# A change to a kernel

A Trainium2 kernel in raw Bass. Each change is traced through the code before it is run; then its result is given, and at the end why.

## The inputs

The reference program's inputs, by name, type and shape:

~~~text
x: float32 [32, 128, 1024]
ctx_4096: float32 [32, 128, 1024]
L0_xattn_Wq: float32 [64, 128]
L0_xattn_bq: float32 [64]
L0_xattn_Wk: float32 [64, 128]
L0_xattn_bk: float32 [64]
L0_xattn_Wv: float32 [128, 128]
L0_xattn_bv: float32 [128]
L0_ffn_weight: float32 [1024, 1024]
L0_ffn_bias: float32 [1024]
L0_ffn_gate_w: float32 [8, 1024]
L0_ffn_in_channel_scale: float32 [8, 1024]
L0_ffn_out_channel_scale: float32 [8, 1024]
L1_xattn_Wq: float32 [1024, 1024]
L1_xattn_bq: float32 [1024]
L1_xattn_Wk: float32 [1024, 1024]
L1_xattn_bk: float32 [1024]
L1_ffn_A: float32 [8, 16, 1024]
L1_ffn_B: float32 [8, 1024, 16]
L1_ffn_Wr: float32 [8, 1024]
L1_ffn_br: float32 [8]
~~~

## The kernel

This version passes the check below. Parts that the changes do not touch are left out, as marked.

~~~python
from contextlib import ExitStack
import concourse.bass as bass
from concourse import mybir
F32 = mybir.dt.float32
F32R = mybir.dt.float32r
ALU = mybir.AluOpType
ACT = mybir.ActivationFunctionType
AX_X = mybir.AxisListType.X
P = 128
HALF = 512
EPS = 1e-5
class Steps:
    def __init__(self, sem, per):
        self.sem, self.per = sem, per
    def begin(self, b):
        self.base, self.n = b * self.per, 0
# ... lines 17 to 20 left out
    def end(self):
        assert self.n == self.per, (self.n, self.per)
def build(nc, x, ctx_, wq0, bq0, wk0, bk0, wv0, bv0, w_ffn, b_ffn, gate, ics, ocs,
          wq1, bq1, wk1, bk1, a1, b1, wr1, br1, out):
    NB, S, D = x.shape
    DQK = wq0.shape[0]
# ... lines 27 to 29 left out
    T = D // P
# ... lines 31 to 34 left out
    with top:
# ... lines 36 to 39 left out
        ident = sb("ident", [P, P])
        ones = sb("ones", [P, T])
        minus_half = sb("minus_half", [P, 1])
        wqT = sb("wqT", [P, P])
        wkT = sb("wkT", [P, P])
        wvT = sb("wvT", [P, P])
        bq_col = sb("bq_col", [P, 1])
        bk_col = sb("bk_col", [P, 1])
# ... lines 48 to 51 left out
        ocs3 = sb("ocs3", [96, D], F32R)
# ... lines 53 to 60 left out
        with ExitStack() as tmp:
# ... lines 62 to 87 left out
            with nc.Block() as block:
                @block.sync
                def _(sp):
# ... lines 91 to 100 left out
                    ):
                        sp.dma_start(dst, src).then_inc(small_in, 16)
                        n_small += 1
                    assert n_small == 14
                    sp.dma_start(a_nat[:, :], a1.rearrange("h r d -> (h r) d")).then_inc(low_in, 16)
                    for h in range(E):
                        sp.dma_start(b_nat[:, :, h, :], b1[h].rearrange("(t p) r -> p t r", p=P)).then_inc(low_in, 16)
                    sp.wait_ge(zeroed, 2)
                    for k in range(3):
                        sp.dma_start(ics_f[32 * k:32 * k + E, :], ics).then_inc(scales_in, 16)
                        sp.dma_start(ocs_f[32 * k:32 * k + E, :], ocs).then_inc(scales_in, 16)
                    sp.dma_start(wf_nat[:, :, :], w_ffn.rearrange("(t p) h -> p t h", p=P)).then_inc(ffn_in, 16)
                @block.gpsimd
                def _(pool):
                    nc.gpsimd.memset(ident[:, :], 0.0).then_inc(ident_made, 1)
# ... lines 116 to 133 left out
                def _(dve):
# ... lines 135 to 138 left out
                    nc.vector.tensor_copy(ocs3[:, :], ocs_f[:, :]).then_inc(split, 1)
                    dve.wait_ge(split, 2)
                    for hi, full in ((ics3, query_bias), (ocs3, ocs_f)):
                        nc.vector.tensor_tensor(hi[64:96, :], full[64:96, :], hi[64:96, :].bitcast(F32), ALU.subtract).then_inc(split, 1)
# ... lines 143 to 171 left out
                def _(pe):
                    pe.wait_ge(ident_made, 2)
                    pe.wait_ge(small_in, 14 * 16)
                    for n, (kind, i) in enumerate(groups):
# ... lines 176 to 204 left out
                        elif kind == "m":
# ... lines 206 to 211 left out
                        elif kind == "rows":
                            for t in range(T):
                                last = nc.tensor.matmul(s[:, :], bq1_col[:, t:t + 1].to_broadcast([P, P]),
                                                        wk_nat[:, t, i * HALF:(i + 1) * HALF], start=t == 0, stop=t == T - 1)
                        else:
# ... lines 217 to 220 left out
                            for t in range(T):
                                last = nc.tensor.matmul(s[:, T:T + 1], bq1_col[:, t:t + 1].to_broadcast([P, P]),
                                                        bk1_col[:, t:t + 1], start=t == 0, stop=t == T - 1)
                        last.then_inc(filled, 1)
        c_in = sb("c_in", [P, D])
        xn = sb("xn", [P, D])
        v_hi = sb("v_hi", [P, T, P], F32R)
        v_lo = sb("v_lo", [P, T, P], F32R)
        q_hl = sb("q_hl", [P, D], F32R)
        q_hm = sb("q_hm", [DQK + 1, D], F32R)
        k_hh = sb("k_hh", [P, D], F32R)
        k_l1 = sb("k_l1", [DQK + 1, D], F32R)
        cT = sb("cT", [P, T, P])
        neg_max = sb("neg_max", [P, DQK + T])
# ... lines 235 to 237 left out
        p_sum = sb("p_sum", [P, D])
# ... lines 239 to 241 left out
        den_inv = sb("den_inv", [P, T])
        den_rows = sb("den_rows", [P, D])
        res = sb("res", [P, D])
        xn_c = sb("xn_c", [P, D])
        xnT = sb("xnT", [P, T, P])
        y_hi = sb("y_hi", [P, T, P], F32R)
        y_lo = sb("y_lo", [P, T, P], F32R)
# ... lines 249 to 265 left out
        route3T = sb("route3T", [96, P], F32R)
# ... lines 267 to 275 left out
        scores = [psum(f"scores{i}", [P, D]) for i in range(2)]
        acc = psum("acc", [P, D])
        shared = [psum(f"shared{i}", [P, HALF]) for i in range(2)]
        const_made = sem("const_made")
        c_loaded = sem("c_loaded")
        xn_loaded = sem("xn_loaded")
# ... lines 282 to 287 left out
        cT_done = sem("cT_done")
        q_done = sem("q_done")
        k_done = sem("k_done")
        v_done = sem("v_done")
        maxscores_done = sem("maxscores_done")
        kw_done = sem("kw_done")
# ... lines 294 to 296 left out
        den_done = sem("den_done")
        den_turned = sem("den_turned")
        kwT_done = sem("kwT_done")
        xnT_done = [None] + [sem(f"xnT_done{i}") for i in (1, 2, 3)]
        route_done = sem("route_done")
        routeT_done = sem("routeT_done")
        iscale_done = sem("iscale_done")
        oscale_done = sem("oscale_done")
        ffn_done = sem("ffn_done")
# ... lines 306 to 311 left out
        cT_a_ready = sem("cT_a_ready")
        cT_b_ready = sem("cT_b_ready")
        k_hi_ready = sem("k_hi_ready")
        q_hi_ready = sem("q_hi_ready")
        q_ready = sem("q_ready")
        k_ready = sem("k_ready")
        v_hi_ready = sem("v_hi_ready")
        v_ready = sem("v_ready")
        row_max = sem("row_max")
        kw_ready = sem("kw_ready")
        max_ready = sem("max_ready")
        exp_ready = sem("exp_ready")
        p_hi_ready = sem("p_hi_ready")
        p_lo_ready = sem("p_lo_ready")
        p_summed = sem("p_summed")
        den_inv_ready = sem("den_inv_ready")
        den_rows_ready = sem("den_rows_ready")
        x1_ready = sem("x1_ready")
        kwT_ready = sem("kwT_ready")
# ... lines 331 to 338 left out
        y_ready = sem("y_ready")
        y_hi_ready = sem("y_hi_ready")
        y_lo_ready = sem("y_lo_ready")
# ... lines 342 to 350 left out
        lowT_ready = sem("lowT_ready")
        out_ready = sem("out_ready")
        dve_prepare = Steps(sem("dve_prepare"), 2)
# ... lines 354 to 357 left out
        def half(h):
            return slice(h * HALF, (h + 1) * HALF)
        def tile4(buf, h):
            return buf[:, 4 * h:4 * h + 4, :].rearrange("p t c -> p (t c)")
        def nth(per, b, n):
            if isinstance(b, int):
                return max(0, per * min(b, NB - 1) + n)
            return b * per + n
# ... lines 366 to 372 left out
        with nc.Block() as block:
            @block.sync
            def _(sp):
                def body(k, prepare, attend, chain):
                    b, a, c = k, k - 1, k - 2
                    if prepare:
                        sp.wait_ge(k_done, nth(2, b - 1, 2))
                        sp.dma_start(c_in[:, :], ctx_[b]).then_inc(c_loaded, 16)
                        sp.wait_ge(v_done, nth(2, b - 1, 2))
                        sp.dma_start(xn[:, :], x[b]).then_inc(xn_loaded, 16)
                    if attend:
                        sp.wait_ge(normed[1], nth(1, a - 1, 1))
                        sp.wait_ge(biased, nth(1, a - 1, 1))
                        sp.dma_start(x1[:, :], x[a]).then_inc(x1_loaded, 16)
                    if chain:
                        sp.wait_ge(att_done, nth(2, c - 1, 2))
                        sp.dma_start(c_val[:, :], ctx_[c]).then_inc(val_loaded, 16)
                        sp.wait_ge(out_ready, nth(2, c, 2))
                        sp.dma_start(out[c], result[:, :]).then_inc(stored, 16)
                iterations(sp, body)
                sp.wait_ge(stored, 16 * NB)
            @block.gpsimd
            def _(pool):
                def norm_scale(i, b):
                    pool.wait_ge(var_ready[i], nth(1, b, 1))
                    pool.wait_ge(normed[i], nth(1, b - 1, 1))
                    pool_norm[i].begin(b)
                    pool_norm[i].chain(pool, nc.gpsimd.tensor_tensor(rstd[i][:, :], var_eps[i][:, :], minus_half[:, :], ALU.pow))
                    nc.gpsimd.tensor_tensor(shift[i][:, :], neg_mean[i][:, :], rstd[i][:, :], ALU.mult).then_inc(shift_ready[i], 1)
                    pool_norm[i].end()
                def body(k, prepare, attend, chain):
                    b, a, c = k, k - 1, k - 2
                    if chain:
                        pool.wait_ge(x1_ready, nth(2, c, 2))
                        pool.wait_ge(out_ready, nth(2, c - 1, 2))
                        nc.gpsimd.tensor_tensor(res[:, :], x1[:, :], bias_rows[:, :], ALU.add).then_inc(biased, 1)
                    if prepare:
                        norm_scale(0, b)
                    for s in range(T):
                        if attend and s >= 1:
                            pool.wait_ge(exp_ready, nth(8, a, s + 1))
                            if s == 1:
                                pool.wait_ge(den_done, nth(1, a - 1, 1))
                                nc.gpsimd.tensor_tensor(p_sum[:, :], prob[0][:, :], prob[1][:, :], ALU.add).then_inc(p_summed, 1)
                            else:
                                pool.wait_ge(p_summed, nth(7, a, s - 1))
                                nc.gpsimd.tensor_tensor(p_sum[:, :], p_sum[:, :], prob[s % 2][:, :], ALU.add).then_inc(p_summed, 1)
# ... lines 420 to 423 left out
                    if attend:
# ... lines 425 to 427 left out
            def _(act):
                def normalize(i, b, to, src):
                    act.wait_ge(shift_ready[i], nth(1, b, 1))
                    nc.scalar.activation(to[:, :], src[:, :], ACT.Identity, bias=shift[i][:, :],
                                         scale=rstd[i][:, :]).then_inc(normed[i], 1)
                def transposed_half(i, c):
                    act.wait_ge(xnT_done[i], nth(2, c, 1))
                    nc.scalar.activation(tile4(xnT, 0), shared[0][:, :], ACT.Identity).then_inc(xnT_a_ready[i], 1)
                def body(k, prepare, attend, chain):
                    b, a, c = k, k - 1, k - 2
                    if chain:
                        act.wait_ge(xnT_done[3], nth(2, c - 1, 2))
                        normalize(1, c, xn_c, x1)
                        act.wait_ge(low_done, nth(1, c - 1, 1))
                        transposed_half(1, c)
                    if attend:
                        act.wait_ge(kw_done, nth(2, a, 1))
                        act.wait_ge(kwT_done, nth(2, a - 1, 2))
                        nc.scalar.activation(kw[:, half(0)], acc[:, half(0)], ACT.Identity).then_inc(kw_ready, 1)
                    if prepare:
                        normalize(0, b, xn, xn)
                    if chain:
                        act.wait_ge(r_max_ready, nth(1, c, 1))
                        nc.scalar.activation(r_exp[0][:, :], shared[0][:, 0:E], ACT.Exp, bias=r_max[0][:, :],
                                             accum_out=r_sum[0][:, :]).then_inc(r_exp_ready, 1)
                        act.wait_ge(routeT_done, nth(1, c, 1))
                        act.wait_ge(oscale_done, nth(2, c - 1, 2))
                        nc.scalar.activation(route3T[:, :], shared[1][0:96, 0:P], ACT.Identity).then_inc(routeT_ready, 1)
                        for h in range(2):
                            act.wait_ge(y_ready, nth(2, c, h + 1))
                            act.wait_ge(ffn_done, nth(2, c - 1, 2))
                            nc.scalar.activation(tile4(y_hi, h), tile4(xnT, h), ACT.Identity).then_inc(y_hi_ready, 1)
                    if attend:
                        act.wait_ge(kw_done, nth(2, a, 2))
                        nc.scalar.activation(kw[:, half(1)], acc[:, half(1)], ACT.Identity).then_inc(kw_ready, 1)
                    if chain:
                        for h in range(2):
                            act.wait_ge(oscale_done, nth(2, c, h + 1))
                            act.wait_ge(x2_ready, nth(2, c - 1, 2))
                            nc.scalar.activation(oscale[:, half(h)], shared[h][:, :], ACT.Identity).then_inc(oscale_ready, 1)
                    if attend:
                        for h in range(2):
                            act.wait_ge(max_turned, nth(2, a, h + 1))
                            nc.scalar.activation(q_hm[DQK:DQK + 1, half(h)], scores[0][DQK:DQK + 1, half(h)],
                                                 ACT.Identity).then_inc(max_ready, 1)
                    for s in range(T):
                        if attend:
                            act.wait_ge(scores_done, nth(8, a, s + 1))
                            act.wait_ge(p_lo_ready, nth(8, a, s - 1))
                            act.wait_ge(p_summed, nth(7, a, (-1, 0, 1)[s] if s < 3 else s - 2))
                            nc.scalar.activation(prob[s % 2][:, :], scores[s % 2][:, :], ACT.Exp).then_inc(exp_ready, 1)
                        if chain and s == 3:
                            act.wait_ge(xnT_done[1], nth(2, c, 2))
                            normalize(2, c, xn_c, res)
                        if chain and s == 5:
                            act.wait_ge(y_lo_ready, nth(2, c, 2))
                            transposed_half(2, c)
                        if chain and s == 6:
                            act_chain.begin(c)
                            act.wait_ge(s_max_ready, nth(1, c, 1))
                            act_chain.chain(act, nc.scalar.activation(r_bias[:, :], r_max[1][:, :], ACT.Identity, scale=SCALE1))
                            act_chain.end()
                            act.wait_ge(attnT_done, nth(1, c - 1, 1))
                            nc.scalar.activation(attn[:, :], shared[0][:, 0:P], ACT.Exp, bias=r_bias[:, :], scale=SCALE1,
                                                 accum_out=r_sum[1][:, :]).then_inc(attn_ready, 1)
                        if chain and s == 7:
                            act.wait_ge(attnT_done, nth(1, c, 1))
                            act.wait_ge(att_done, nth(2, c - 1, 2))
                            nc.scalar.activation(attnT[:, :], shared[1][:, 0:P], ACT.Identity).then_inc(attnT_ready, 1)
                    if prepare:
                        for h in range(2):
                            act.wait_ge(q_done, nth(2, b, h + 1))
# ... lines 500 to 523 stand in the diff
                            act.wait_ge(pv_done, nth(8, b - 1, 8))
                            nc.scalar.activation(tile4(v_hi, h), scores[0][:, half(h)], ACT.Identity).then_inc(v_hi_ready, 1)
                    if chain:
# ... lines 527 to 537 stand in the diff
                nc.vector.memset(k_l1[DQK:DQK + 1, :].bitcast(F32), 1.0).then_inc(const_made, 1)
                nc.vector.memset(neg_max[:, :], 0.0).then_inc(const_made, 1)
                nc.vector.memset(route3[:, :].bitcast(F32), 0.0).then_inc(const_made, 1)
                dve.wait_ge(const_made, 3)
                def statistics(steps, i, b, src):
                    dve.wait_ge(shift_ready[i], nth(1, b - 1, 1))
                    nc.vector.bn_stats(stat[i][:, 0:6], src[:, half(0)])
                    steps.chain(dve, nc.vector.bn_stats(stat[i][:, 6:12], src[:, half(1)]))
                    nc.vector.memset(var_eps[i][:, :], EPS)
                    steps.chain(dve, nc.vector.bn_aggr(mean_var[i][:, :], stat[i][:, :]))
                    nc.vector.tensor_scalar(neg_mean[i][:, :], mean_var[i][:, 0:1], -1.0, None, ALU.mult)
                    nc.vector.tensor_tensor(var_eps[i][:, :], mean_var[i][:, 1:2], var_eps[i][:, :], ALU.add).then_inc(var_ready[i], 1)
                def row_maximum(a, t):
                    dve.wait_ge(maxscores_done, nth(8, a, t + 1))
                    dve.wait_ge(max_turned, nth(2, a - 1, 2))
                    nc.vector.tensor_reduce(neg_max[:, DQK + t:DQK + t + 1], scores[t % 2][:, :], AX_X, ALU.max,
                                            negate=True).then_inc(row_max, 1)
                def transposed_half(i, c):
                    dve.wait_ge(xnT_done[i], nth(2, c, 2))
                    nc.vector.tensor_copy(tile4(xnT, 1), shared[1][:, :]).then_inc(xnT_b_ready[i], 1)
                def half_of_x2(c, h):
                    dve.wait_ge(ffn_done, nth(2, c, h + 1))
                    dve.wait_ge(oscale_ready, nth(2, c, h + 1))
                    dve_chain.chain(dve, nc.vector.tensor_tensor(oscale[:, half(h)], shared[h][:, :], oscale[:, half(h)], ALU.mult))
                    nc.vector.tensor_tensor(res[:, half(h)], res[:, half(h)], oscale[:, half(h)], ALU.add).then_inc(x2_ready, 1)
                def body(k, prepare, attend, chain):
                    b, a, c = k, k - 1, k - 2
                    if chain:
                        dve_chain.begin(c)
                    if attend:
# ... lines 568 to 591 stand in the diff
                        dve_chain.chain(dve, nc.vector.tensor_scalar(route[:, :], r_exp[0][:, :], r_inv[0][:, :], None, ALU.mult))
                        dve.wait_ge(routeT_done, nth(1, c - 1, 1))
                        nc.vector.tensor_copy(route3[:, 0:E], route[:, :])
# ... lines 595 to 620 stand in the diff
                            dve.wait_ge(pv_done, nth(8, a, s - 1))
                            nc.vector.tensor_copy(p_hi[s % 2][:, :], prob[s % 2][:, :]).then_inc(p_hi_ready, 1)
# ... lines 623 to 631 stand in the diff
                            transposed_half(2, c)
                        if chain and s == 4:
                            dve.wait_ge(sc1_done, nth(1, c, 1))
                            nc.vector.tensor_reduce(r_max[1][:, :], shared[0][:, 0:P], AX_X, ALU.max,
                                                    negate=True).then_inc(s_max_ready, 1)
                        if chain and s == 6:
                            dve.wait_ge(attn_ready, nth(1, c, 1))
                            dve_chain.chain(dve, nc.vector.reciprocal(r_inv[1][:, :], r_sum[1][:, :]))
                    if chain:
                        for h in range(2):
                            dve.wait_ge(att_done, nth(2, c, h + 1))
                            nc.vector.scalar_tensor_tensor(res[:, half(h)], shared[h][:, :], r_inv[1][:, :], res[:, half(h)],
# ... lines 644 to 649 stand in the diff
                            dve.wait_ge(kwT_done, nth(2, a, h + 1))
                            nc.vector.tensor_tensor(kwT[:, 4 * h:4 * h + 4, :], shared[h][:, :].rearrange("p (t c) -> p t c", t=4),
                                                    key_bias[:, 4 * h:4 * h + 4].unsqueeze(2).to_broadcast([P, 4, P]),
# ... lines 653 to 682 stand in the diff
                        dve.wait_ge(lowT_done, nth(1, c - 1, 1))
# ... lines 684 to 694 stand in the diff
                        for h in range(2):
                            dve.wait_ge(den_rows_ready, nth(2, a, h + 1))
# ... lines 697 to 702 stand in the diff
                    if chain:
                        dve.wait_ge(stored, nth(16, c - 1, 16))
                        for h in range(2):
                            dve.wait_ge(out_done, nth(2, c, h + 1))
                            nc.vector.tensor_tensor(result[:, half(h)], shared[h][:, :], res[:, half(h)], ALU.add).then_inc(out_ready, 1)
                        dve_chain.end()
                iterations(dve, body)
            @block.tensor
            def _(pe):
                mm = nc.tensor.matmul
                pe.wait_ge(const_made, 3)
                def transposes(h, src, semaphore):
                    for j in range(4):
                        t = 4 * h + j
                        last = nc.tensor.transpose(shared[h][:, j * P:(j + 1) * P], src[:, t * P:(t + 1) * P], ident[:, :])
                    last.then_inc(semaphore, 1)
                def query_scores(a, t):
                    if t == 0:
# ... lines 721 to 727 stand in the diff
                    last.then_inc(maxscores_done, 1)
                def keys_through_queries(a, t):
                    h = t // 4
                    if t == 0:
                        pe.wait_ge(x1_ready, nth(2, a - 1, 2))
                        pe.wait_ge(cT_a_ready, nth(1, a, 1))
                        pe.wait_ge(cT_b_ready, nth(1, a, 1))
                    for f in (2 * (t % 4), 2 * (t % 4) + 1):
# ... lines 736 to 746 stand in the diff
                    elif s == 1:
                        pe.wait_ge(row_max, nth(8, a, 8))
                    else:
                        pe.wait_ge(exp_ready, nth(8, a, s - 1))
                    for h in range(2):
                        mm(scores[s % 2][:, half(h)], k_hh[:, s * P:(s + 1) * P], q_hl[:, half(h)], start=True, stop=False)
                        last = mm(scores[s % 2][:, half(h)], k_l1[:, s * P:(s + 1) * P], q_hm[:, half(h)], start=False, stop=True)
                    last.then_inc(scores_done, 1)
                def weigh_values(a, s):
                    if s == 0:
                        pe.wait_ge(kw_ready, nth(2, a, 2))
                        pe.wait_ge(v_ready, nth(2, a, 2))
                    pe.wait_ge(p_hi_ready, nth(8, a, s + 1))
                    pe.wait_ge(p_lo_ready, nth(8, a, s + 1))
                    for v, p, first, end in ((v_hi, p_hi, s == 0, False), (v_lo, p_hi, False, False), (v_hi, p_lo, False, s == T - 1)):
                        for h in range(2):
                            last = mm(acc[:, half(h)], v[:, s, :], p[s % 2][:, half(h)], start=first, stop=end)
                    last.then_inc(pv_done, 1)
                def body(k, prepare, attend, chain):
                    b, a, c = k, k - 1, k - 2
# ... lines 767 to 787 stand in the diff
                                for j in range(4):
                                    f = 4 * h + j
# ... lines 790 to 801 stand in the diff
                            for j in range(4):
                                t = 4 * h + j
                                last = nc.tensor.transpose(scores[0][0:DQK + 1, t * P:(t + 1) * P], neg_max[:, t:t + DQK + 1],
                                                           ident[:, :])
                            last.then_inc(max_turned, 1)
                    if chain:
# ... lines 808 to 820 stand in the diff
                        if chain and s == 3:
                            pe.wait_ge(normed[2], nth(1, c, 1))
                            for h in range(2):
                                transposes(h, xn_c, xnT_done[2])
                        if chain and s == 4:
# ... lines 826 to 829 left out
                            for f in range(T):
                                mm(shared[0][:, 0:P], xnT[:, f, :], kwT[:, f, :], start=f == 0, stop=False)
                            mm(shared[0][:, 0:P], key_col[:, :].to_broadcast([P, P]), ident[:, :], start=False,
                               stop=True).then_inc(sc1_done, 1)
                        if chain and s == 6:
                            pe.wait_ge(attn_ready, nth(1, c, 1))
                            nc.tensor.transpose(shared[1][:, 0:P], attn[:, :], ident[:, :]).then_inc(attnT_done, 1)
                        if prepare and s == 7:
                            pe.wait_ge(c_loaded, nth(16, b, 16))
                            pe.wait_ge(exp_ready, nth(8, a, 7))
                            for h in range(2):
                                mm(scores[0][:, half(h)], wqT[:, :], c_in[:, half(h)], start=True, stop=True).then_inc(q_done, 1)
                        if chain and s == 7:
                            pe.wait_ge(attnT_ready, nth(1, c, 1))
                            pe.wait_ge(val_loaded, nth(16, c, 16))
                            for h in range(2):
# ... lines 846 to 853 stand in the diff
                    if prepare:
# ... lines 855 to 869 stand in the diff
                        for f in range(T):
# ... lines 871 to 881 stand in the diff
                        for h in range(2):
                            for j in range(4):
                                t = 4 * h + j
                                last = mm(scores[0][:, t * P:(t + 1) * P], xn[:, t * P:(t + 1) * P], wvT[:, :], start=True, stop=True)
# ... lines 886 to 908 stand in the diff
        'L0_ffn_weight', 'L0_ffn_bias', 'L0_ffn_gate_w', 'L0_ffn_in_channel_scale', 'L0_ffn_out_channel_scale',
        'L1_xattn_Wq', 'L1_xattn_bq', 'L1_xattn_Wk', 'L1_xattn_bk', 'L1_ffn_A', 'L1_ffn_B', 'L1_ffn_Wr', 'L1_ffn_br']
# ... lines 911 to 924 left out
~~~

## The check

Each version is built for the chip and then run in the instruction-level simulator with its race detector on. The run must end, and the outputs must be finite and agree with the reference within bounds. A version can fail by a data race, a semaphore race, a deadlock, NaN or inf, wrong values, a read of memory that it has not written, or a refusal by the build. The simulator fills memory that was never written with NaN and refuses most reads of bytes that still belong to an earlier tile.

## Change 1, to the kernel above

~~~diff
--- before.py
+++ after.py
@@ -500,24 +500,29 @@
                             nc.scalar.activation(q_hl[:, half(h)], scores[0][:, half(h)], ACT.Identity, bias=bq_col[:, :])
                             nc.scalar.activation(q_hm[0:DQK, half(h)], scores[0][0:DQK, half(h)], ACT.Identity,
                                                  bias=bq_col[0:DQK, :]).then_inc(q_hi_ready, 1)
+                    if prepare:
+                        for h in range(2):
+                            act.wait_ge(k_done, nth(2, b, h + 1))
+                            nc.scalar.activation(k_hh[:, half(h)], scores[1][:, half(h)], ACT.Identity,
+                                                 bias=bk_col[:, :]).then_inc(k_hi_ready, 1)
+                    if chain:
+                        act.wait_ge(xnT_done[2], nth(2, c, 2))
+                        normalize(3, c, xn_c, res)
+                    if prepare:
                         act.wait_ge(cT_done, nth(2, b, 1))
                         act.wait_ge(kw_done, nth(2, b - 1, 2))
                         nc.scalar.activation(tile4(cT, 0), shared[0][:, :], ACT.Identity).then_inc(cT_a_ready, 1)
                     if chain:
-                        act.wait_ge(xnT_done[2], nth(2, c, 2))
-                        normalize(3, c, xn_c, res)
-                    if prepare:
-                        for h in range(2):
-                            act.wait_ge(k_done, nth(2, b, h + 1))
-                            nc.scalar.activation(k_hh[:, half(h)], scores[1][:, half(h)], ACT.Identity,
-                                                 bias=bk_col[:, :]).then_inc(k_hi_ready, 1)
-                    if chain:
                         act.wait_ge(sc1_done, nth(1, c, 1))
                         transposed_half(3, c)
-                    if chain:
                         act.wait_ge(l_max_ready, nth(1, c, 1))
                         nc.scalar.activation(r_exp[1][:, :], logit[:, :], ACT.Exp, bias=r_max[2][:, :],
                                              accum_out=r_sum[2][:, :]).then_inc(l_exp_ready, 1)
+                    if attend:
+                        for h in range(2):
+                            act.wait_ge(den_turned, nth(2, a, h + 1))
+                            act.wait_ge(x1_ready, nth(2, a - 1, 2))
+                            nc.scalar.activation(den_rows[:, half(h)], scores[1][:, half(h)], ACT.Identity).then_inc(den_rows_ready, 1)
                     if prepare:
                         for h in range(2):
                             act.wait_ge(v_done, nth(2, b, h + 1))
@@ -527,11 +532,6 @@
                         act.wait_ge(lowT_done, nth(1, c, 1))
                         act.wait_ge(out_done, nth(2, c - 1, 2))
                         nc.scalar.activation(low_T[:, :], shared[1][:, 0:P], ACT.Identity).then_inc(lowT_ready, 1)
-                    if attend:
-                        for h in range(2):
-                            act.wait_ge(den_turned, nth(2, a, h + 1))
-                            act.wait_ge(x1_ready, nth(2, a - 1, 2))
-                            nc.scalar.activation(den_rows[:, half(h)], shared[h][:, :], ACT.Identity).then_inc(den_rows_ready, 1)
                 iterations(act, body)
             @block.vector
             def _(dve):
@@ -568,24 +568,18 @@
                         dve_attend.begin(a)
                         row_maximum(a, 0)
                         row_maximum(a, 1)
-                        row_maximum(a, 2)
                     if chain:
                         dve.wait_ge(low_done, nth(1, c - 1, 1))
                         transposed_half(1, c)
-                    if prepare:
-                        dve.wait_ge(xn_loaded, nth(16, b, 16))
-                        dve_prepare.begin(b)
-                        statistics(dve_prepare, 0, b, xn)
-                        dve_prepare.end()
-                    if attend:
+                    if attend:
+                        row_maximum(a, 2)
                         row_maximum(a, 3)
-                        row_maximum(a, 4)
                     if chain:
                         dve.wait_ge(route_done, nth(1, c, 1))
                         nc.vector.tensor_reduce(r_max[0][:, :], shared[0][:, 0:E], AX_X, ALU.max,
                                                 negate=True).then_inc(r_max_ready, 1)
                     if attend:
-                        row_maximum(a, 5)
+                        row_maximum(a, 4)
                     if chain:
                         dve.wait_ge(r_exp_ready, nth(1, c, 1))
                         dve_chain.chain(dve, nc.vector.reciprocal(r_inv[0][:, :], r_sum[0][:, :]))
@@ -595,26 +589,33 @@
                         dve_chain.chain(dve, nc.vector.tensor_copy(route3[:, 64:64 + E], route[:, :]))
                         nc.vector.tensor_tensor(route3[:, 32:32 + E], route[:, :], route3[:, 0:E].bitcast(F32),
                                                 ALU.subtract).then_inc(route_ready, 1)
+                    if prepare:
+                        dve.wait_ge(xn_loaded, nth(16, b, 16))
+                        dve_prepare.begin(b)
+                        statistics(dve_prepare, 0, b, xn)
+                        dve_prepare.end()
+                    if attend:
+                        row_maximum(a, 5)
+                        row_maximum(a, 6)
+                    if chain:
+                        for h in range(2):
+                            dve.wait_ge(iscale_done, nth(2, c, h + 1))
+                            nc.vector.tensor_tensor(tile4(xnT, h), tile4(xnT, h), shared[h][:, :], ALU.mult).then_inc(y_ready, 1)
+                    if attend:
+                        row_maximum(a, 7)
+                    if chain:
+                        for h in range(2):
+                            dve.wait_ge(y_hi_ready, nth(2, c, h + 1))
+                            dve.wait_ge(ffn_done, nth(2, c - 1, 2))
+                            nc.vector.tensor_tensor(tile4(y_lo, h), tile4(xnT, h), tile4(y_hi, h).bitcast(F32),
+                                                    ALU.subtract).then_inc(y_lo_ready, 1)
                         dve.wait_ge(val_loaded, nth(16, c, 16))
                         dve.wait_ge(sc1_done, nth(1, c - 1, 1))
                         dve_chain.chain(dve, nc.vector.tensor_tensor_reduce(
                             out=den_rows[:, :], in0=c_val[:, :], in1=query_bias[:, :], scale=1.0, scalar=0.0,
                             op0=ALU.mult, op1=ALU.add, accum_out=key_sum[:, :]))
                         nc.vector.tensor_tensor(key_col[:, :], key_sum[:, :], bqbk[:, :], ALU.add).then_inc(key_col_ready, 1)
-                    if attend:
-                        row_maximum(a, 6)
-                        row_maximum(a, 7)
-                    if chain:
-                        for h in range(2):
-                            dve.wait_ge(iscale_done, nth(2, c, h + 1))
-                            nc.vector.tensor_tensor(tile4(xnT, h), tile4(xnT, h), shared[h][:, :], ALU.mult).then_inc(y_ready, 1)
-                        for h in range(2):
-                            dve.wait_ge(y_hi_ready, nth(2, c, h + 1))
-                            dve.wait_ge(ffn_done, nth(2, c - 1, 2))
-                            nc.vector.tensor_tensor(tile4(y_lo, h), tile4(xnT, h), tile4(y_hi, h).bitcast(F32),
-                                                    ALU.subtract).then_inc(y_lo_ready, 1)
                         dve.wait_ge(biased, nth(1, c, 1))
-                        half_of_x2(c, 0)
                     for s in range(T):
                         if attend:
                             dve.wait_ge(exp_ready, nth(8, a, s + 1))
@@ -623,9 +624,9 @@
                             dve.wait_ge(p_hi_ready, nth(8, a, s + 1))
                             nc.vector.tensor_tensor(p_lo[s % 2][:, :], prob[s % 2][:, :], p_hi[s % 2][:, :].bitcast(F32),
                                                     ALU.subtract).then_inc(p_lo_ready, 1)
-                        if chain and s == 0:
+                        if chain and s == 1:
+                            half_of_x2(c, 0)
                             half_of_x2(c, 1)
-                        if chain and s == 1:
                             dve.wait_ge(x2_ready, nth(2, c, 2))
                             statistics(dve_chain, 2, c, res)
                         if chain and s == 3:
@@ -644,6 +645,12 @@
                                                            ALU.mult, ALU.add).then_inc(x3_ready, 1)
                         dve.wait_ge(x3_ready, nth(2, c, 2))
                         statistics(dve_chain, 3, c, res)
+                    if prepare:
+                        for h in range(2):
+                            dve.wait_ge(q_hi_ready, nth(2, b, h + 1))
+                            nc.vector.scalar_tensor_tensor(q_hl[DQK:P, half(h)], scores[0][DQK:P, half(h)], bq_col[DQK:P, :],
+                                                           q_hl[DQK:P, half(h)].bitcast(F32), ALU.add,
+                                                           ALU.subtract).then_inc(q_ready, 1)
                     if attend:
                         dve.wait_ge(sc1_done, nth(1, a - 1, 1))
                         for h in range(2):
@@ -653,30 +660,24 @@
                                                     ALU.add).then_inc(kwT_ready, 1)
                     if prepare:
                         for h in range(2):
-                            dve.wait_ge(q_hi_ready, nth(2, b, h + 1))
-                            nc.vector.scalar_tensor_tensor(q_hl[DQK:P, half(h)], scores[0][DQK:P, half(h)], bq_col[DQK:P, :],
-                                                           q_hl[DQK:P, half(h)].bitcast(F32), ALU.add,
-                                                           ALU.subtract).then_inc(q_ready, 1)
-                        dve.wait_ge(cT_done, nth(2, b, 2))
-                        dve.wait_ge(kw_done, nth(2, b - 1, 2))
-                        nc.vector.tensor_copy(tile4(cT, 1), shared[1][:, :]).then_inc(cT_b_ready, 1)
-                        for h in range(2):
                             dve.wait_ge(k_hi_ready, nth(2, b, h + 1))
                             nc.vector.scalar_tensor_tensor(k_l1[0:DQK, half(h)], scores[1][0:DQK, half(h)], bk_col[0:DQK, :],
                                                            k_hh[0:DQK, half(h)].bitcast(F32), ALU.add,
                                                            ALU.subtract).then_inc(k_ready, 1)
+                        dve.wait_ge(cT_done, nth(2, b, 2))
+                        dve.wait_ge(kw_done, nth(2, b - 1, 2))
+                        nc.vector.tensor_copy(tile4(cT, 1), shared[1][:, :]).then_inc(cT_b_ready, 1)
                     if chain:
                         transposed_half(3, c)
+                    if attend:
+                        dve.wait_ge(den_done, nth(1, a, 1))
+                        dve.wait_ge(den_turned, nth(2, a - 1, 2))
+                        nc.vector.reciprocal(den_inv[:, :], scores[1][:, 0:T * T].rearrange("p (t e) -> p t e", t=T)[:, :, 0]
+                                             ).then_inc(den_inv_ready, 1)
                     if chain:
                         dve.wait_ge(low_done, nth(1, c, 1))
                         dve_chain.chain(dve, nc.vector.tensor_tensor(logit[:, :], shared[0][:, HR:HR + E], br_rows[:, :], ALU.add))
                         nc.vector.tensor_reduce(r_max[2][:, :], logit[:, :], AX_X, ALU.max, negate=True).then_inc(l_max_ready, 1)
-                    if attend:
-                        dve.wait_ge(den_done, nth(1, a, 1))
-                        dve.wait_ge(den_turned, nth(2, a - 1, 2))
-                        nc.vector.reciprocal(den_inv[:, :], shared[1][:, 0:T * T].rearrange("p (t e) -> p t e", t=T)[:, :, 0]
-                                             ).then_inc(den_inv_ready, 1)
-                    if chain:
                         dve.wait_ge(l_exp_ready, nth(1, c, 1))
                         dve_chain.chain(dve, nc.vector.reciprocal(r_inv[2][:, :], r_sum[2][:, :]))
                         dve_chain.chain(dve, nc.vector.tensor_scalar(route1[:, :], r_exp[1][:, :], r_inv[2][:, :], LORA, ALU.mult, ALU.mult))
@@ -684,11 +685,6 @@
                         nc.vector.tensor_tensor(low[:, :].rearrange("p (h r) -> p h r", h=E),
                                                 shared[0][:, 0:HR].rearrange("p (h r) -> p h r", h=E),
                                                 route1[:, :].unsqueeze(2).to_broadcast([P, E, R]), ALU.mult).then_inc(low_ready, 1)
-                    if prepare:
-                        for h in range(2):
-                            dve.wait_ge(v_hi_ready, nth(2, b, h + 1))
-                            nc.vector.tensor_tensor(tile4(v_lo, h), scores[0][:, half(h)], tile4(v_hi, h).bitcast(F32),
-                                                    ALU.subtract).then_inc(v_ready, 1)
                     if attend:
                         dve.wait_ge(pv_done, nth(8, a, 8))
                         dve.wait_ge(x1_loaded, nth(16, a, 16))
@@ -697,6 +693,12 @@
                             dve_attend.chain(dve, nc.vector.tensor_tensor(den_rows[:, half(h)], acc[:, half(h)], den_rows[:, half(h)], ALU.mult))
                             nc.vector.scalar_tensor_tensor(x1[:, half(h)], den_rows[:, half(h)], bv_col[:, :], x1[:, half(h)],
                                                            ALU.add, ALU.add).then_inc(x1_ready, 1)
+                    if prepare:
+                        for h in range(2):
+                            dve.wait_ge(v_hi_ready, nth(2, b, h + 1))
+                            nc.vector.tensor_tensor(tile4(v_lo, h), scores[0][:, half(h)], tile4(v_hi, h).bitcast(F32),
+                                                    ALU.subtract).then_inc(v_ready, 1)
+                    if attend:
                         dve.wait_ge(x1_ready, nth(2, a, 2))
                         statistics(dve_attend, 1, a, x1)
                         dve_attend.end()
@@ -721,7 +723,9 @@
                         pe.wait_ge(q_ready, nth(2, a, 2))
                         pe.wait_ge(k_ready, nth(2, a, 2))
                         pe.wait_ge(v_ready, nth(2, a, 2))
-                    if t >= 2:
+                    elif t == 1:
+                        pe.wait_ge(den_rows_ready, nth(2, a - 1, 2))
+                    else:
                         pe.wait_ge(row_max, nth(8, a, t - 1))
                     for h in range(2):
                         last = mm(scores[t % 2][:, half(h)], q_hl[:, t * P:(t + 1) * P], k_hh[:, half(h)], start=True, stop=True)
@@ -736,11 +740,12 @@
                         last = mm(acc[:, half(h)], cT[:, f, :], mT[:, f, half(h)], start=f == 0, stop=f == T - 1)
                     if f == T - 1:
                         last.then_inc(kw_done, 1)
-                def feed_forward(h):
-                    for f in range(T):
+                def feed_forward(h, fs):
+                    for f in fs:
                         mm(shared[h][:, :], y_hi[:, f, :], signT[:, f, half(h)], start=f == 0, stop=False)
                         last = mm(shared[h][:, :], y_lo[:, f, :], signT[:, f, half(h)], start=False, stop=f == T - 1)
-                    last.then_inc(ffn_done, 1)
+                    if f == T - 1:
+                        last.then_inc(ffn_done, 1)
                 def key_scores(a, s):
                     if s == 0:
                         pe.wait_ge(max_ready, nth(2, a, 2))
@@ -767,21 +772,21 @@
                     for t in range(T):
                         if attend:
                             query_scores(a, t)
-                        if chain and t == 2:
+                        if chain and t == 1:
                             pe.wait_ge(normed[1], nth(1, c, 1))
                             for h in range(2):
                                 pe.wait_ge(out_ready, nth(2, c - 1, h + 1))
                                 transposes(h, xn_c, xnT_done[1])
-                        if chain and t == 4:
+                        if chain and t == 3:
                             pe.wait_ge(xnT_a_ready[1], nth(1, c, 1))
                             pe.wait_ge(xnT_b_ready[1], nth(1, c, 1))
                             for f in range(T):
                                 last = mm(shared[0][:, 0:E], xnT[:, f, :], gateT[:, f, 0:E], start=f == 0, stop=f == T - 1)
                             last.then_inc(route_done, 1)
-                        if chain and t == 6:
+                        if chain and t == 5:
                             pe.wait_ge(route_ready, nth(1, c, 1))
                             nc.tensor.transpose(shared[1][0:96, 0:P], route3[:, :].bitcast(F32), ident[:, :]).then_inc(routeT_done, 1)
-                        if chain and t == 7:
+                        if chain and t == 6:
                             pe.wait_ge(routeT_ready, nth(1, c, 1))
                             pe.wait_ge(r_exp_ready, nth(1, c, 1))
                             for h in range(2):
@@ -790,12 +795,12 @@
                                     last = mm(shared[h][:, j * P:(j + 1) * P], ics3[:, f * P:(f + 1) * P], route3T[:, :],
                                               start=True, stop=True)
                                 last.then_inc(iscale_done, 1)
+                        if chain and t == 7:
+                            for h in range(2):
+                                pe.wait_ge(y_ready, nth(2, c, h + 1))
+                                mm(shared[h][:, :], route3T[:, :], ocs3[:, half(h)], start=True, stop=True).then_inc(oscale_done, 1)
                         if attend:
                             keys_through_queries(a, t)
-                    if chain:
-                        for h in range(2):
-                            pe.wait_ge(y_ready, nth(2, c, h + 1))
-                            mm(shared[h][:, :], route3T[:, :], ocs3[:, half(h)], start=True, stop=True).then_inc(oscale_done, 1)
                     if attend:
                         pe.wait_ge(row_max, nth(8, a, 8))
                         for h in range(2):
@@ -808,13 +813,14 @@
                         pe.wait_ge(y_lo_ready, nth(2, c, 2))
                         pe.wait_ge(y_hi_ready, nth(2, c, 2))
                         pe.wait_ge(oscale_ready, nth(2, c, 1))
-                        feed_forward(0)
+                        feed_forward(0, range(0, 3))
                     if attend:
                         key_scores(a, 0)
                         key_scores(a, 1)
                     if chain:
+                        feed_forward(0, range(3, T))
                         pe.wait_ge(oscale_ready, nth(2, c, 2))
-                        feed_forward(1)
+                        feed_forward(1, range(T))
                     for s in range(T):
                         if attend and s + 2 < T:
                             key_scores(a, s + 2)
@@ -846,8 +852,11 @@
                                 mm(shared[h][:, :], attnT[:, :], c_val[:, half(h)], start=True, stop=True).then_inc(att_done, 1)
                         if attend:
                             weigh_values(a, s)
-                    if attend:
-                        pe.wait_ge(kw_ready, nth(2, a, 2))
+                    if prepare:
+                        pe.wait_ge(exp_ready, nth(8, a, 8))
+                        for h in range(2):
+                            mm(scores[1][:, half(h)], wkT[:, :], c_in[:, half(h)], start=True, stop=True).then_inc(k_done, 1)
+                    if attend:
                         for h in range(2):
                             pe.wait_ge(x3_ready, nth(2, c, h + 1))
                             transposes(h, kw, kwT_done)
@@ -855,15 +864,18 @@
                         for h in range(2):
                             pe.wait_ge(kwT_ready, nth(2, a, h + 1))
                             transposes(h, c_in, cT_done)
-                        pe.wait_ge(exp_ready, nth(8, a, 8))
-                        for h in range(2):
-                            mm(scores[1][:, half(h)], wkT[:, :], c_in[:, half(h)], start=True, stop=True).then_inc(k_done, 1)
                     if chain:
                         pe.wait_ge(normed[3], nth(1, c, 1))
                         for h in range(2):
                             pe.wait_ge(kwT_ready, nth(2, a, h + 1))
                             pe.wait_ge((cT_a_ready, cT_b_ready)[h], nth(1, b, 1))
                             transposes(h, xn_c, xnT_done[3])
+                    if attend:
+                        pe.wait_ge(p_summed, nth(7, a, 7))
+                        pe.wait_ge(k_ready, nth(2, b, 2))
+                        for t in range(T):
+                            last = mm(scores[1][:, t * T:(t + 1) * T], p_sum[:, t * P:(t + 1) * P], ones[:, :], start=True, stop=True)
+                        last.then_inc(den_done, 1)
                     if chain:
                         pe.wait_ge(xnT_a_ready[3], nth(1, c, 1))
                         pe.wait_ge(xnT_b_ready[3], nth(1, c, 1))
@@ -871,11 +883,13 @@
                             last = mm(shared[0][:, 0:HR + E], xnT[:, f, :], lowT[:, f, :], start=f == 0, stop=f == T - 1)
                         last.then_inc(low_done, 1)
                     if attend:
-                        pe.wait_ge(p_summed, nth(7, a, 7))
-                        pe.wait_ge(cT_b_ready, nth(1, b, 1))
-                        for t in range(T):
-                            last = mm(shared[1][:, t * T:(t + 1) * T], p_sum[:, t * P:(t + 1) * P], ones[:, :], start=True, stop=True)
-                        last.then_inc(den_done, 1)
+                        pe.wait_ge(den_inv_ready, nth(1, a, 1))
+                        for h in range(2):
+                            for j in range(4):
+                                t = 4 * h + j
+                                last = nc.tensor.transpose(scores[1][:, t * P:(t + 1) * P],
+                                                           den_inv[:, t:t + 1].to_broadcast([P, P]), ident[:, :])
+                            last.then_inc(den_turned, 1)
                     if prepare:
                         pe.wait_ge(normed[0], nth(1, b, 1))
                         pe.wait_ge(q_ready, nth(2, b, 2))
@@ -886,23 +900,9 @@
                             last.then_inc(v_done, 1)
                     if chain:
                         pe.wait_ge(low_ready, nth(1, c, 1))
-                        pe.wait_ge(den_inv_ready, nth(1, a, 1))
                         nc.tensor.transpose(shared[1][:, 0:P], low[:, :], ident[:, :]).then_inc(lowT_done, 1)
-                    if attend:
-                        pe.wait_ge(den_inv_ready, nth(1, a, 1))
-                        pe.wait_ge(cT_a_ready, nth(1, b, 1))
-                        for h in range(2):
-                            if h == 1:
-                                pe.wait_ge(lowT_ready, nth(1, c, 1))
-                            for j in range(4):
-                                t = 4 * h + j
-                                last = nc.tensor.transpose(shared[h][:, j * P:(j + 1) * P],
-                                                           den_inv[:, t:t + 1].to_broadcast([P, P]), ident[:, :])
-                            last.then_inc(den_turned, 1)
-                    if chain:
                         pe.wait_ge(lowT_ready, nth(1, c, 1))
                         for h in range(2):
-                            pe.wait_ge(den_rows_ready, nth(2, a, h + 1))
                             mm(shared[h][:, :], low_T[:, :], bT[:, half(h)], start=True, stop=True).then_inc(out_done, 1)
                 iterations(pe, body)
 _INS = ['x', 'ctx_4096', 'L0_xattn_Wq', 'L0_xattn_bq', 'L0_xattn_Wk', 'L0_xattn_bk', 'L0_xattn_Wv', 'L0_xattn_bv',
~~~

### Trace

**Step 1. The hunks in order.**
- ACT, iteration tail: the `k_hh` evacuation and `normalize(3, ...)` move before the `cT` copy. The `den_rows` copy moves before `v_hi` and reads `scores[1]` instead of `shared[h]`.
- - DVE, head: `row_maximum` 2, 4 and 5 shift later, and `statistics(dve_prepare, 0, b, xn)` leaves its place before the `route_done` wait.
- DVE, middle: the statistics block lands after `route_ready`. `key_sum` goes behind `y_lo`, and `half_of_x2(c, 0)` goes to s == 1.
- DVE, tail: `q_ready` goes before `kwT`, `k_ready` before `cT_b`, and `den_inv` (from `scores[1]`) before `logit`. `v_lo` goes after `x1`.
- PE, `query_scores`: t == 1 now waits on `den_rows_ready`.
- PE, `feed_forward`: it takes a range of `f`.
- PE, t loop: chain work moves to t = 1, 3, 5, 6, 7.
- PE, tail: `k_done` comes before the `kwT` transposes. `den_done` and `den_turned` move to `scores[1]`, and `out` drops its `den_rows_ready` wait.

**Step 2. ACT tail.** Can the new order block against PE? PE issues the keys into `scores[1]` after `exp_ready` 8, needing nothing from the ACT tail. ACT then meets `k_done`, then `normalize(3)` (fed by `x3_ready`, which DVE raises before its own tail), then `cT_done`. PE reaches the `cT` transposes after `kwT_ready`, which DVE gives once `q_ready` and `kwT_done` are past. No cycle lies here. Lines 420 to 427, on Pool, are left out and may hold the remaining `norm_scale` calls.

**Step 3. `scores[1]` as the new home of the denominators.** Does PE overwrite something still being read? Before `den_done`, PE has `pe.wait_ge(k_ready, nth(2, b, 2))`, and `k_ready` follows `k_hi_ready`, so both readers of the keys are finished. At b = NB the clamp makes that wait already true. `pe.wait_ge(p_summed, nth(7, a, 7))` then covers it, because Pool's s = 7 add follows `exp_ready` 8. The transposes of `den_inv` wait on `den_inv_ready`, raised by the reader of the old contents. The next iteration's `query_scores` at t == 1 waits on `den_rows_ready` 2(a-1)+2. The bank is ordered.

**Step 4. `shared` banks.** Low transposes go into `shared[1]` after `low_ready`, with `xnT_b_ready[3]` already waited for before the low matmul. The `out` matmuls follow `low_ready` (last read of `shared[0]`) and `lowT_ready` (last read of `shared[1]`). Nothing of the denominators remains in these banks, so the dropped wait guarded nothing here.

**Step 5. The moved `statistics(0)`.** Which queues depend on it? DVE ends it with `.then_inc(var_ready[i], 1)`. Pool's `norm_scale(0, b)` has `pool.wait_ge(var_ready[i], nth(1, b, 1))` and later raises `shift_ready[0]`. ACT's `normalize(0, b, xn, xn)` has `act.wait_ge(shift_ready[i], nth(1, b, 1))`. That ACT call stands before the unchanged lines `act.wait_ge(r_max_ready, nth(1, c, 1))` and the Exp that does `.then_inc(r_exp_ready, 1)`.

On DVE the new order is: `r_max_ready`, `row_maximum(a, 4)`, then `dve.wait_ge(r_exp_ready, nth(1, c, 1))`, then the `route` work, and only after `route_ready` the statistics. So does DVE need ACT past `normalize(0)`, while `normalize(0)` needs DVE past that wait?

Run by hand:
- k = 0: prepare only. DVE has no `r_exp_ready` wait. It runs the statistics, `var_ready[0]` = 1, Pool gives `shift_ready[0]` = 1, and ACT normalizes.
- k = 1: prepare and attend, no chain. The same, with both counts reaching 2.
- k = 2: b = 2, a = 1, c = 0, all three parts. ACT does `normalize(1)`, `transposed_half(1)` and `kw` half 0, then waits for `shift_ready[0]` >= 3. DVE raises `r_max_ready` = 1, does `row_maximum(1, 4)`, then waits for `r_exp_ready` >= 1. `r_exp_ready` is 0, since its only shown increment stands behind ACT's wait. Pool waits for `var_ready[0]` >= 3, and it is 2, because the third increment stands behind DVE's wait.

ACT waits on Pool, Pool on DVE, DVE on ACT.

**Step 6. Can anything break the ring?** Might an earlier increment satisfy one of the waits? `nth(1, 2, 1)` is 3 and needs the third statistics. `nth(1, 0, 1)` for `r_exp_ready` is 1 and needs the first Exp. Each count has one producer, once per batch element. The PSUM page of the Trainium skill states that the ScalarE, VectorE and GpSimdE queues are strict FIFO, and the waits stand in each engine's own stream, so the Exp cannot slip ahead of `normalize(0)`. In the old order the statistics stood before the `route_done` wait, so DVE fed Pool first; that order is gone, and no hunk moves ACT's `normalize(0)`.

The ring needs an iteration that has both prepare and chain, so NB of at least 3. `iterations` is in lines left out. The symbolic branch of `nth` and the three-stage body point to a steady loop in which all three parts are on.

**Step 7. DVE and PE in the t loop.** Does the rest of the t loop hold up to that point? PE's t = 3 gate matmul needs `xnT_b_ready[1]`, which DVE issues after `row_maximum(a, 1)`. `query_scores(3)` needs `row_max` 2, already there. `row_maximum(a, 4)` needs `query_scores(4)`, which needs `row_max` 3, reached before it. DVE therefore does arrive at the `r_exp_ready` wait. PE then stops at t = 5 on `route_ready`, or later on `row_max`.

**Step 8. Other places.** `feed_forward(0, range(0, 3))` starts at f == 0 and stops at f == 7 in the second call. The key scores between them go to other banks, so the accumulation group stays intact. `half_of_x2(c, 0)` at s == 1 needs `ffn_done` 1, which PE raises before its s loop. `row_maximum(a, 7)` before `y_lo` matches `query_scores(7)`, issued before the `y_ready` wait at t = 7. The `key_sum` write into `den_rows` precedes the ACT write through `den_inv_ready`. No fault comes from these.

**Step 9. Weighing.** One fault was found, met in the first iteration that both prepares and chains, on every schedule: ACT at `normalize(0)`, Pool at `norm_scale(0)` and DVE at `r_exp_ready` hold each other. No data race or wrong value was seen ahead of it. The forecast is a hang, with the remaining doubt resting on the unseen `iterations`.

Verdict before the run: it deadlocks (chance of passing: 4 in 100).

### Result

The version failed with a data race.

~~~text
RaceCondition: Single-core race (core 0)
WRITE(c_in) without proper synchronization with prior op READ(c_in) which is PE instruction #312, but this WRITE is only synchronized with PE instructions through #311. The current op is SDMA packets on HWDGE queue of SP (qSPDynamicHW) engines 0,1,2,3,4,5,6,7,8,9,10,11,12,13,14,15 (#32 on engine 0).
Prior Instruction I-2367 :  PE Matmult wait:S[kwT_ready]>=0 out=[dt.float32@shared0_set:[[512, 128], [1, 128]]] in=[dt.float32@ident_set:[[128, 128], [1, 128]], dt.float32@c_in_set:[[1024, 128], [1, 128]]] start_tensor_calc=True stop_tensor_calc=True is_transpose=True tile_size=(128, 128) tile_position=(0, 0) 
Current Instruction I-566 :  SP DMACopy wait:S[k_done]>=2 out=[dt.float32@c_in_set:[[1024, 128], [1, 1024]]] in=[dt.float32@in_ctx_4096_set+131072:[[1024, 128], [1, 1024]]] queue=qSPDynamicHW mode=Copy oob_is_err=True cce_op=AluOpType.bypass single_packet=False ant_dge_precooked=True  update:S[c_loaded]+=16
~~~

## Trying a fix

SP instruction I-566 writes `c_in` for b = 1 after only `k_done` >= 2, while PE instruction I-2367, a transpose of `c_in` into `shared0`, is #312 and that wait covers PE only through #311. The change issues the `k_done` matmuls before `transposes(h, c_in, cT_done)`; before it, the key matmuls were the last readers. SP therefore has to wait for the second `cT_done` of batch element b - 1, a wait that keeps the new PE order. No other printed load of `c_in` exists. Steps 5 and 6 also hold: in an iteration with all parts, ACT's `normalize(0, b, xn, xn)`, Pool and DVE's moved statistics form a ring, likely met after k = 1. Issuing that normalize behind the `route3T` copy opens it and leaves DVE's new order alone.

~~~diff
--- before.py
+++ after.py
@@ -377,5 +377,5 @@
                     b, a, c = k, k - 1, k - 2
                     if prepare:
-                        sp.wait_ge(k_done, nth(2, b - 1, 2))
+                        sp.wait_ge(cT_done, nth(2, b - 1, 2))
                         sp.dma_start(c_in[:, :], ctx_[b]).then_inc(c_loaded, 16)
                         sp.wait_ge(v_done, nth(2, b - 1, 2))
@@ -445,6 +445,4 @@
                         act.wait_ge(kwT_done, nth(2, a - 1, 2))
                         nc.scalar.activation(kw[:, half(0)], acc[:, half(0)], ACT.Identity).then_inc(kw_ready, 1)
-                    if prepare:
-                        normalize(0, b, xn, xn)
                     if chain:
                         act.wait_ge(r_max_ready, nth(1, c, 1))
@@ -454,4 +452,7 @@
                         act.wait_ge(oscale_done, nth(2, c - 1, 2))
                         nc.scalar.activation(route3T[:, :], shared[1][0:96, 0:P], ACT.Identity).then_inc(routeT_ready, 1)
+                    if prepare:
+                        normalize(0, b, xn, xn)
+                    if chain:
                         for h in range(2):
                             act.wait_ge(y_ready, nth(2, c, h + 1))
~~~

The second `cT_done` follows the last `c_in` transpose, and PE reaches it without the next load, so SP's wait neither races nor blocks. ACT now raises `r_exp_ready` and `routeT_ready` before it needs the statistics, which DVE issues after `route_ready`; no count changes. `normed[0]` is needed only by the value matmuls at PE's tail. The remaining risk is the unseen Pool lines and some ordering that the first race hid. Chance of passing: 86 in 100.

The patched version passed the check.

The run confirms both edits together, on the simulator's schedule; the patched version was not run on a chip. The `cT_done` wait cures the race. The hunk for the ring was not tested alone. `normalize(0, b, xn, xn)` directly behind the `r_exp` Exp would open that ring too. The forecast's "needed only by the value matmuls" is false: Pool also has `pool.wait_ge(normed[i], nth(1, b - 1, 1))`.

## Why change 1 failed

A DMA refill of a buffer that compute engines read must wait for their last reads; the rule comes from the code's own use of the buffer. Formerly `k_done` marked that read, because the key matmuls stood behind the transposes and, as the TensorE page of the Trainium skill says, matmuls complete in program order. A chip is exposed too, since `k_done` holds nothing back after it and the DMA can replace bytes still to be transposed.

The trace in hindsight. No step visited SP's refill of `c_in`. Step 1 recorded that "`k_done` comes before the `kwT` transposes", and step 3 followed only the PSUM side, `scores[1]`. What `k_done` means to its waiter on SP was not checked. Step 9's "No data race or wrong value was seen" tells only that nobody looked there; a race did lie ahead of the ring.

The ring of step 5 holds on the printed lines, but needs an iteration with all three parts, k = 2 at the earliest; `iterations`, which decides whether one occurs, is left out. The race is met by the k = 1 reload, so it comes first. In step 7 the alternative "or later on `row_max`" is false: `query_scores(5)` needs only `row_max` 4, which is reached, so in the ring PE stops at t = 5 on `route_ready`. The hang was not run. The patched version does not have it: `normalize(0, b, xn, xn)` now stands after the `route3T` copy, so ACT raises `r_exp_ready` before it waits for `shift_ready[0]`. The verdict "it deadlocks" weighed only the one fault found, so it named a failure that the run did not reach.

To carry over. When a change reorders two readers of one buffer on an engine, find every wait on the semaphore of the reader that used to be last, above all the DMA that refills the buffer, and check that it still marks the last read.
